# A change to a kernel

A Trainium2 kernel in raw Bass. Each change is traced through the code before it is run; then its result is given, and at the end why.

## The inputs

From the reference program:

~~~python
kernel_name = 'mk_xattn_ffn_d1_seqx_r4_f7fc60'
~~~

The reference program's inputs, by name, type and shape:

~~~text
x: float32 [4, 1024, 256]
ctx_768: float32 [4, 154, 192]
L0_xattn_Wq: float32 [256, 1024]
L0_xattn_Wk: float32 [192, 1024]
L0_xattn_Wv: float32 [192, 1024]
L0_xattn_Wo: float32 [1024, 256]
L0_xattn_bo: float32 [256]
L0_ffn_w_gate: float32 [704, 256]
L0_ffn_w_up: float32 [704, 256]
L0_ffn_w_down: float32 [256, 704]
~~~

## The kernel

This version passes the check below.

~~~python
from contextlib import ExitStack
import concourse.bass as bass
from concourse import mybir
ALU = mybir.AluOpType
ACT = mybir.ActivationFunctionType
AX_X = mybir.AxisListType.X
F32 = mybir.dt.float32
F32R = mybir.dt.float32r
U32 = mybir.dt.uint32
P = 128
BLOCK = 16
EPS = 1e-5
EXPONENT = 0x7F800000
STEP = 1.5 * 2.0**22
TIES_DOWN = 1.0 - 2.0**-22
LEAST_SCALE = 1e-12
def xattn_ffn_kernel(nc: bass.Bass, x, ctx_768, Wq, Wk, Wv, Wo, bo, w_gate, w_up, w_down, out):
    NB, N, C = x.shape
    _, M, CC = ctx_768.shape
    INNER = Wq.shape[1]
    F = w_gate.shape[0]
    D = 64
    H = INNER // D
    SCALE = float(D) ** -0.5
    KT = C // P
    PAIRS = H // 2
    GROUPS = H // 4
    TILES = NB * N // P
    TPB = N // P
    SLOTS = PAIRS
    UM = 2 * M
    GM = 4 * M
    LAST = GM - 4 * P
    GAP = 3 * P - UM
    VG = GM + GAP
    FT = -(-F // P)
    FP = FT * P
    Q = 4
    QF = F // Q
    CTX_T = -(-NB * M // P)
    assert KT == 2 and CC == P + 64 and 4 * P < GM <= 5 * P and 2 * P < UM < 3 * P and H % 4 == 0 and F % (Q * BLOCK) == 0
    x_rows = x.rearrange("b n c -> (b n) c")
    out_rows = out.rearrange("b n c -> (b n) c")
    ctx_rows = ctx_768.rearrange("b m c -> (b m) c")
    with ExitStack() as stack:
        def sb(name, shape, dt=F32):
            return stack.enter_context(nc.sbuf_tensor(name, shape, dt))
        def sem(name):
            return stack.enter_context(nc.semaphore(name))
        ident = sb("ident", [P, P])
        pow_arg = sb("pow_arg", [P, 1])
        bo_all = sb("bo_all", [P, C])
        Wk_sb = sb("Wk_sb", [P, 2, INNER])
        Wv_sb = sb("Wv_sb", [P, 2, INNER])
        Wo_sb = sb("Wo_sb", [P, PAIRS, C])
        WqT = sb("WqT", [P, PAIRS, C])
        ctxT = sb("ctxT", [P, 2, NB * M])
        WGU = sb("WGU", [P, KT, 2, 2, F], F32R)
        WD = sb("WD", [P, FT, 2 * C], F32R)
        A_sb = sb("A_sb", [P, PAIRS, 2, KT, UM], F32R)
        B_sb = sb("B_sb", [P, GROUPS * 5, 2 * C], F32R)
        xa = [sb(f"xa{i}", [P, C]) for i in range(2)]
        xr = [sb(f"xr{i}", [P, C]) for i in range(2)]
        xln1 = sb("xln1", [P, C])
        xT = [[sb(f"xT_{n}{i}", [P, KT, P], F32R) for n in ("hi", "lo")] for i in range(2)]
        probs = sb("probs", [P, GROUPS * VG])
        pT = [[sb(f"pT_{n}{i}", [P, 3, P], F32R) for n in ("hi", "lo")] for i in range(2)]
        negmax = sb("negmax", [P, H])
        sums = sb("sums", [P, H])
        rsum = sb("rsum", [P, H])
        st1, mv1, ve1, rs1 = sb("st1", [P, 6]), sb("mv1", [P, 2]), sb("ve1", [P, 1]), sb("rs1", [P, 1])
        st2, mv2, ve2, rs2 = sb("st2", [P, 6]), sb("mv2", [P, 2]), sb("ve2", [P, 1]), sb("rs2", [P, 1])
        x1 = [sb(f"x1_{i}", [P, C]) for i in range(2)]
        xln2 = sb("xln2", [P, C])
        xn, xc = sb("xn", [P, C]), sb("xc", [P, C])
        xam, xsc, xri = (sb(n, [P, C // BLOCK]) for n in ("xam", "xsc", "xri"))
        xqT = [sb(f"xqT_{n}", [P, KT, P], F32R) for n in ("hi", "lo")]
        eh = sb("eh", [P, F])
        gu = sb("gu", [P, Q, 2, QF])
        hn, hc = sb("hn", [P, FP]), sb("hc", [P, F])
        ham, hsc, hri = (sb(n, [P, F // BLOCK]) for n in ("ham", "hsc", "hri"))
        hqT = [sb(f"hqT_{n}", [P, FT, P], F32R) for n in ("hi", "lo")]
        y = [sb(f"y{i}", [P, C]) for i in range(2)]
        weights = probs[:, 0:H * M]
        heads = weights.rearrange("p (h m) -> p h m", h=H)
        KT_sb = probs[:, 0:PAIRS * M].rearrange("p (u m) -> p u m", u=PAIRS)
        VT_sb = probs[:, :]
        Wq_sb = probs[:, 0:KT * INNER].rearrange("p (k n) -> p k n", k=KT)
        room = probs[:, KT * INNER:]
        ROOM = room.shape[1] // CC
        assert 0 < ROOM < CTX_T - 1 and (CTX_T - ROOM) * CC <= F
        def ctx_block(r):
            return room[:, r * CC:(r + 1) * CC] if r < ROOM else hc[:, (r - ROOM) * CC:(r - ROOM + 1) * CC]
        VT_HALF = GROUPS // 2 * VG
        assert PAIRS * M <= VT_HALF
        raw = [eh[:, :], gu[:, 0:2, :, :].rearrange("p q i n -> p (q i n)")]
        def bank(name):
            return stack.enter_context(nc.psum_tensor(name, [P, 512], F32))
        ring = [bank(f"ring{i}") for i in range(4)]
        ps_s = ring[0:2]
        ps_t = ring[2:4]
        ps_o = bank("ps_o")
        ps_g = bank("ps_g")
        ps_m = bank("ps_m")
        ps_d = bank("ps_d")
        ld_ctx, ld_w, ld_wq, ld_bo = sem("ld_ctx"), sem("ld_w"), sem("ld_wq"), sem("ld_bo")
        ld_raw = [sem("ld_raw0"), sem("ld_raw1")]
        ld_xa = [sem("ld_xa0"), sem("ld_xa1")]
        ld_xr = [sem("ld_xr0"), sem("ld_xr1")]
        st_y = [sem("st_y0"), sem("st_y1")]
        wpad_v, ident_p, pow_p, ctxpad_v, vz_v, hpad_p = (
            sem(n) for n in ("wpad_v", "ident_p", "pow_p", "ctxpad_v", "vz_v", "hpad_p"))
        pre_mm, pre_ev = sem("pre_mm"), sem("pre_ev")
        raw_v, raw_p, raw_mm, raw_hi, raw_lo = (sem(n) for n in ("raw_v", "raw_p", "raw_mm", "raw_hi", "raw_lo"))
        k_mm, v_mm, k_ev, v_ev = sem("k_mm"), sem("v_mm"), sem("k_ev"), sem("v_ev")
        ab_mm, ab_hi, ab_lo = sem("ab_mm"), sem("ab_hi"), sem("ab_lo")
        ln1_v, ln1_p, xln1_v = sem("ln1_v"), sem("ln1_p"), sem("xln1_v")
        xT_mm, xT_hi, xT_lo = sem("xT_mm"), sem("xT_hi"), sem("xT_lo")
        s_mm, max_v, exp_a, rsum_v, norm_p = (sem(n) for n in ("s_mm", "max_v", "exp_a", "rsum_v", "norm_p"))
        t_mm, pT_hi, pT_lo, o_mm = sem("t_mm"), sem("pT_hi"), sem("pT_lo"), sem("o_mm")
        xr_p, x1_v, ln2_v, ln2_p, xln2_v = (sem(n) for n in ("xr_p", "x1_v", "ln2_v", "ln2_p", "xln2_v"))
        xq_v, xq_p, xqT_mm, xqT_hi, xqT_lo = (sem(n) for n in ("xq_v", "xq_p", "xqT_mm", "xqT_hi", "xqT_lo"))
        gu_mm, gu_a, gu_p, e_a, ri_v, h_v = (sem(n) for n in ("gu_mm", "gu_a", "gu_p", "e_a", "ri_v", "h_v"))
        hq_v, hq_p, hqT_mm, hqT_hi, hqT_lo = (sem(n) for n in ("hq_v", "hq_p", "hqT_mm", "hqT_hi", "hqT_lo"))
        d_mm, y_a, y_v = sem("d_mm"), sem("y_a"), sem("y_v")
        block = stack.enter_context(nc.Block())
        def some(count):
            return not isinstance(count, int) or count > 0
        def schedule(eng, batch, step):
            every, early, late = range(SLOTS), range(SLOTS // 2), range(SLOTS // 2, SLOTS)
            batch(0)
            for t in range(4):
                step(t // 2, t % 2, every, True, t >= 1, t >= 2, t >= 3, 0 if t == 0 else None)
            with eng.Fori(2, TPB // 2) as pair:
                step(pair, 0, every)
                step(pair, 1, every)
            with eng.Fori(1, NB) as b:
                step(b * (TPB // 2), 0, early, own=False)
                batch(b)
                step(b * (TPB // 2), 0, early, before=False, gate=False, down=False, first=b)
                step(b * (TPB // 2), 0, late)
                step(b * (TPB // 2), 1, every)
                with eng.Fori(1, TPB // 2) as j:
                    step(b * (TPB // 2) + j, 0, every)
                    step(b * (TPB // 2) + j, 1, every)
            step(TILES // 2, 0, every, own=False)
            step(TILES // 2, 1, every, own=False, before=False)
            step(TILES // 2 + 1, 0, every, own=False, before=False, gate=False)
        CHUNKS = FT + C // P
        RAW_N = [2 * C] * FT + [F] * (C // P)
        RAW_T = [0]
        for c in range(CHUNKS):
            RAW_T.append(RAW_T[-1] + (1 if c < FT else 2))
        RAW_LD = [16 * (2 if c < FT else 1) for c in range(CHUNKS)]
        STAGES, PERIOD = 5, 3
        BATCH_PLACE = {1 + 3 * i: i for i in range(9)}
        STEP_PLACE = {(i // SLOTS, i % SLOTS): 9 + i for i in range(2 * SLOTS + 1)}
        assert max(STEP_PLACE.values()) == PERIOD * (CHUNKS - 1) + STAGES - 1
        def turns(turn, place, stages):
            for c in range(CHUNKS):
                if place is not None and place - PERIOD * c in stages:
                    turn(c, place - PERIOD * c)
        def batch_turn(turn, b, n):
            if isinstance(b, int) and b == 0:
                turns(turn, BATCH_PLACE.get(n), range(STAGES))
        def step_turn(turn, t, k, stages=range(STAGES)):
            if isinstance(t, int):
                turns(turn, STEP_PLACE.get((t, k)), stages)
        KV = PAIRS // 2
        A_JOBS = PAIRS * KT
        B_ORDER = [(g, j) for top in range(GROUPS - 1, 0, -2) for g, j in
                   ((top, 0), (top, 2), (top - 1, 0), (top - 1, 2), (top - 1, 4))]
        AB = A_JOBS + len(B_ORDER)
        V_AT = KV + A_JOBS
        B_AT = V_AT + KV
        def ab_bank(n):
            return ring[(KV + n if n < A_JOBS else B_AT + n - A_JOBS) % 4]
        def ab_dst(n, part):
            if n < A_JOBS:
                up, k, s = n // 4, n // 2 % 2, n % 2
                return A_sb[:, 2 * up:2 * up + 2, part, k, s * M:(s + 1) * M], M
            g, j = B_ORDER[n - A_JOBS]
            at = 5 * g + j
            two_blocks = slice(at, at + 2) if j < 4 else slice(at, at + 6, 5)
            return B_sb[:, two_blocks, part * C:(part + 1) * C], C
        def ab_src(n, width):
            return ab_bank(n)[:, 0:2 * width].rearrange("p (i m) -> p i m", i=2)
        def blocks(u):
            return 3 if u % 2 else 2
        def b_at(u, j):
            return 5 * (u // 2) + 2 * (u % 2) + j
        def rows_of(u, j):
            return LAST if u % 2 and j == 2 else P
        def two(ap, step):
            return ap.rearrange("p (i m) -> p i m", m=M) if ap.shape[1] == 2 * M else \
                bass.AP(ap.tensor, ap.offset, [ap.ap[0], [step, 2], [1, M]])
        def parts(ps, n):
            return ps[:, 0:n * P].rearrange("p (k n) -> p k n", n=P)
        def raw_dst(c, r, part):
            if c < FT:
                rows = min(P, F - c * P)
                dst = WGU[:, :, part, :, c * P:c * P + rows].rearrange("p k g n -> p g k n")
                return dst, ps_m[:, :].rearrange("p (g k n) -> p g k n", g=2, k=KT)[:, :, :, 0:rows]
            o = part * C + (c - FT) * P
            return WD[:, 3 * r:3 * r + 3, o:o + P], parts(ps_m, 3)
        @block.sync
        def _(sp):
            full = CTX_T - 1
            sp.dma_start(room[:, 0:ROOM * CC].rearrange("p (r c) -> p r c", r=ROOM),
                         ctx_rows[0:ROOM * P, :].rearrange("(r p) c -> p r c", p=P)).then_inc(ld_ctx, 16)
            sp.dma_start(hc[:, 0:(full - ROOM) * CC].rearrange("p (r c) -> p r c", c=CC),
                         ctx_rows[ROOM * P:full * P, :].rearrange("(r p) c -> p r c", p=P)).then_inc(ld_ctx, 16)
            sp.dma_start(ctx_block(full)[0:NB * M - full * P, :], ctx_rows[full * P:, :]).then_inc(ld_ctx, 16)
            sp.dma_start(Wq_sb, Wq.rearrange("(k p) n -> p k n", p=P)).then_inc(ld_wq, 16)
            for w_sb, w in ((Wk_sb, Wk), (Wv_sb, Wv)):
                sp.dma_start(w_sb[:, 0, :], w[0:P, :]).then_inc(ld_w, 16)
                sp.dma_start(w_sb[0:CC - P, 1, :], w[P:CC, :]).then_inc(ld_w, 16)
            def load_xa(par, rows):
                sp.dma_start(xa[par][:, :], x_rows[rows, :]).then_inc(ld_xa[par], 16)
            def load_xr(par, rows):
                sp.dma_start(xr[par][:, :], x_rows[rows, :]).then_inc(ld_xr[par], 16)
            load_xa(0, bass.ts(0, P))
            sp.dma_start(Wo_sb[:, :, :], Wo.rearrange("(q p) n -> p q n", p=P)).then_inc(ld_w, 16)
            load_xa(1, bass.ts(1, P))
            for c in range(CHUNKS):
                if c >= 2:
                    sp.wait_ge(raw_p, 4 * (c - 2) + 1)
                if c < FT:
                    rows = min(P, F - c * P)
                    for i, w in enumerate((w_gate, w_up)):
                        sp.dma_start(raw[c % 2][0:rows, i * C:(i + 1) * C], w[c * P:c * P + rows, :])\
                          .then_inc(ld_raw[c % 2], 16)
                else:
                    sp.dma_start(raw[c % 2][:, :], w_down[(c - FT) * P:(c - FT + 1) * P, :])\
                      .then_inc(ld_raw[c % 2], 16)
                if c == 2:
                    sp.dma_start(bo_all[:, :], bo.rearrange("(a n) -> a n", a=1).to_broadcast([P, C]))\
                      .then_inc(ld_bo, 16)
                    load_xr(0, bass.ts(0, P))
                    load_xr(1, bass.ts(1, P))
            def store(pair, par):
                t = 2 * pair + par
                sp.wait_ge(y_v, t + 1)
                sp.dma_start(out_rows[bass.ts(t, P), :], y[par][:, :]).then_inc(st_y[par], 16)
            def tile_io(pair, par, stores):
                t = 2 * pair + par
                sp.wait_ge(xln1_v, t - 1)
                load_xa(par, bass.ts(t, P))
                sp.wait_ge(x1_v, t - 1)
                load_xr(par, bass.ts(t, P))
                if stores:
                    store(pair - 2, par)
            tile_io(1, 0, False)
            tile_io(1, 1, False)
            with sp.Fori(2, TILES // 2) as pair:
                tile_io(pair, 0, True)
                tile_io(pair, 1, True)
            sp.wait_ge(xln1_v, TILES - 1)
            load_xa(0, bass.ts(0, P))
            for t in range(TILES - 4, TILES):
                store(t // 2, t % 2)
            for par in range(2):
                sp.wait_ge(st_y[par], 16 * (TILES // 2))
        @block.gpsimd
        def _(pool):
            pool.memset(ident[:, :], 0.0).then_inc(ident_p, 1)
            pool.wait_ge(ident_p, 1)
            pool.affine_select(out=ident[:, :], in_=ident[:, :], compare_op=ALU.not_equal, fill=1.0,
                               base=0, pattern=[[-1, P]], channel_multiplier=1).then_inc(ident_p, 1)
            pool.memset(pow_arg[:, :], -0.5).then_inc(pow_p, 1)
            pool.memset(hn[:, F:FP], 0.0).then_inc(hpad_p, 1)
            def divide(v, src, ri, ready, done):
                pool.wait_ge(*ready)
                b = src.rearrange("p (b k) -> p b k", k=BLOCK)
                pool.tensor_tensor(v.rearrange("p (b k) -> p b k", k=BLOCK), b,
                                   ri.unsqueeze(2).to_broadcast(list(b.shape)), ALU.mult).then_inc(done, 1)
            def fp4(v, c, scale, done, before, ready, stages=range(3)):
                b = v.rearrange("p (b k) -> p b k", k=BLOCK)
                for i in stages:
                    if i == 0:
                        pool.wait_ge(*ready)
                        pool.tensor_tensor(v, v, c, ALU.add).then_inc(done, 1)
                    else:
                        pool.wait_ge(done, before + i)
                    if i == 1:
                        pool.tensor_tensor(v, v, c, ALU.subtract).then_inc(done, 1)
                    if i == 2:
                        pool.tensor_tensor(b, b, scale.unsqueeze(2).to_broadcast(list(b.shape)), ALU.mult)\
                            .then_inc(done, 1)
            def rstd(ve, rs, ready, done):
                pool.wait_ge(*ready)
                pool.tensor_tensor(rs[:, :], ve[:, :], pow_arg[:, :], ALU.pow).then_inc(done, 1)
            pool.wait_ge(pow_p, 1)
            rstd(ve1, rs1, (ln1_v, 4), ln1_p)
            def turn(c, stage):
                n = RAW_N[c]
                if stage == 0:
                    if c >= 1:
                        pool.wait_ge(raw_mm, RAW_T[c])
                    divide(hn[:, 0:n], raw[c % 2][:, 0:n], hri[:, 0:n // BLOCK], (raw_v, 6 * c + 4), raw_p)
                if stage == 1:
                    fp4(hn[:, 0:n], hc[:, 0:n], hsc[:, 0:n // BLOCK], raw_p, 4 * c + 1, (raw_v, 6 * c + 6))
            def batch(b):
                for n in range(AB):
                    batch_turn(turn, b, n)
            def normalise(t, u):
                pool.wait_ge(rsum_v, PAIRS * t + u + 1)
                unit = heads[:, 2 * u:2 * u + 2, :]
                pool.tensor_tensor(unit, unit, rsum[:, 2 * u:2 * u + 2].unsqueeze(2)
                                   .to_broadcast([P, 2, M]), ALU.mult).then_inc(norm_p, 1)
            def quantise_hidden(n, stages):
                fp4(hn[:, 0:F], hc[:, :], hsc[:, :], hq_p, 3 * n, (hq_v, 7 * n + 7), stages)
            def step(pair, par, slots, own=True, before=True, gate=True, down=True, first=None):
                t = 2 * pair + par
                e, f, d = t - 1, t - 2, t - 3
                for k in slots:
                    if before and k == 0:
                        normalise(e, PAIRS - 1)
                    if own and k >= 1:
                        normalise(t, k - 1)
                    step_turn(turn, t, k)
                    if own and k == 1:
                        rstd(ve1, rs1, (ln1_v, 4 * t + 8), ln1_p)
                    if gate and 2 <= k < Q + 2:
                        q = k - 2
                        pool.wait_ge(gu_a, 2 * (Q * f + q + 1))
                        pool.tensor_tensor(gu[:, q, 0, :], gu[:, q, 0, :], gu[:, q, 1, :], ALU.mult).then_inc(gu_p, 1)
                    if down and k == 1:
                        quantise_hidden(d, (0,))
                    if down and k == 2:
                        quantise_hidden(d, (1, 2))
                    if own and k == 3:
                        pool.wait_ge(ld_xr[par], 16 * (pair + 1))
                        if isinstance(t, int) and t == 0:
                            pool.wait_ge(ld_bo, 16)
                        pool.tensor_tensor(xr[par][:, :], xr[par][:, :], bo_all[:, :], ALU.add).then_inc(xr_p, 1)
                    if before and k == 4:
                        rstd(ve2, rs2, (ln2_v, 4 * e + 4), ln2_p)
                    if before and k == 6:
                        if some(e):
                            pool.wait_ge(xqT_mm, e)
                        divide(xn[:, :], xln2[:, :], xri[:, :], (xq_v, 6 * e + 4), xq_p)
                    if before and k == 7:
                        fp4(xn[:, :], xc[:, :], xsc[:, :], xq_p, 4 * e + 1, (xq_v, 6 * e + 6))
            schedule(pool, batch, step)
        @block.scalar
        def _(act):
            def hi_part(dst, src, ready, done):
                act.wait_ge(*ready)
                act.activation(dst, src, ACT.Copy).then_inc(done, 1)
            act.wait_ge(ctxpad_v, 1)
            for r in range(CTX_T):
                rows = min(P, NB * M - r * P)
                act.wait_ge(pre_mm, r + 1)
                act.activation(ctxT[:, 0, r * P:r * P + rows], ring[r % 4][:, 0:rows], ACT.Copy)
                act.activation(ctxT[0:CC - P, 1, r * P:r * P + rows], ring[r % 4][0:CC - P, P:P + rows], ACT.Copy)\
                   .then_inc(pre_ev, 1)
            for p in range(PAIRS):
                act.wait_ge(pre_mm, CTX_T + p + 1)
                act.activation(WqT[:, p, :], ring[(CTX_T + p) % 4][:, 0:C], ACT.Copy, scale=SCALE).then_inc(pre_ev, 1)
            hi_part(xT[0][0][:, :, :], parts(ps_m, KT), (xT_mm, 1), xT_hi)
            def turn(c, stage):
                n = RAW_T[c] + stage - 3
                if stage >= 3 and n < RAW_T[c + 1]:
                    hi_part(*raw_dst(c, stage - 3, 0), (raw_mm, n + 1), raw_hi)
            def batch(b):
                for n in range(AB):
                    if n == A_JOBS:
                        for j in range(KV):
                            act.wait_ge(v_mm, KV * b + j + 1)
                            act.wait_ge(vz_v, 2 * b + (1 if j < KV // 2 else 2))
                            src = ring[(V_AT + j) % 4][:, 0:2 * M].rearrange("p (i m) -> p i m", i=2)
                            group = VT_sb[:, (GROUPS - 1 - j) * VG:(GROUPS - j) * VG]
                            for s in range(2):
                                dst = group[64 * s:64 * s + 64, s * M:s * M + 3 * P + M]
                                ins = act.activation(two(dst, 3 * P), src[64 * s:64 * s + 64, :, :], ACT.Copy)
                            ins.then_inc(v_ev, 1)
                    batch_turn(turn, b, n)
                    dst, width = ab_dst(n, 0)
                    hi_part(dst, ab_src(n, width), (ab_mm, AB * b + n + 1), ab_hi)
            def weights_hi(t, u):
                if some(PAIRS * t + u - 1):
                    act.wait_ge(o_mm, PAIRS * t + u - 1)
                hi_part(pT[u % 2][0][:, 0:blocks(u), :], parts(ps_t[u % 2], blocks(u)),
                        (t_mm, PAIRS * t + u + 1), pT_hi)
            def step(pair, par, slots, own=True, before=True, gate=True, down=True, first=None):
                t = 2 * pair + par
                e, f, d = t - 1, t - 2, t - 3
                for k in slots:
                    if own:
                        step_turn(turn, t, k, (3, 4))
                    if before and k < 3:
                        weights_hi(e, k + PAIRS - 3)
                    if own and k >= 3:
                        weights_hi(t, k - 3)
                    if gate and k == 1:
                        hi_part(xqT[0][:, :, :], parts(ps_m, KT), (xqT_mm, f + 1), xqT_hi)
                    if down and k in (4, 5):
                        r = k - 4
                        hi_part(hqT[0][:, 3 * r:3 * r + 3, :], parts(ps_m, 3), (hqT_mm, 2 * d + r + 1), hqT_hi)
                    if own and k == 6:
                        hi_part(xT[1 - par][0][:, :, :], parts(ps_m, KT), (xT_mm, t + 2), xT_hi)
                    if gate and 2 <= k < Q + 2:
                        q = k - 2
                        quarter = slice(q * QF, (q + 1) * QF)
                        if q == 0 and not some(f):
                            act.wait_ge(raw_p, 4 * CHUNKS)
                        elif q == 0:
                            act.wait_ge(hq_v, 7 * f - 2)
                        act.wait_ge(gu_mm, Q * f + q + 1)
                        act.activation(eh[:, quarter], ps_g[:, 0:QF], ACT.Exp, scale=-1.0).then_inc(gu_a, 1)
                        act.activation(gu[:, q, :, :], ps_g[:, 0:2 * QF].rearrange("p (i n) -> p i n", i=2), ACT.Copy)\
                            .then_inc(gu_a, 1)
                        act.wait_ge(gu_a, 2 * Q * f + 2 * q + 1)
                        act.activation(eh[:, quarter], eh[:, quarter], ACT.Copy, bias=1.0).then_inc(e_a, 1)
                    if own:
                        act.wait_ge(max_v, PAIRS * t + k + 1)
                        for s in range(2):
                            h = 2 * k + s
                            ins = act.activation(heads[:, h, :], ps_s[k % 2][:, s * M:(s + 1) * M], ACT.Exp,
                                                 bias=negmax[:, h:h + 1], accum_out=sums[:, h:h + 1])
                        ins.then_inc(exp_a, 1)
                    if down and k == 3:
                        at = pair - 2 + par
                        act.wait_ge(x1_v, d + 1)
                        if some(at):
                            act.wait_ge(st_y[1 - par], 16 * at)
                        act.activation(y[1 - par][:, :], x1[1 - par][:, :], ACT.Copy).then_inc(y_a, 1)
            schedule(act, batch, step)
        @block.vector
        def _(dve):
            def lo_part(dst, src, hi, ready, done):
                dve.wait_ge(*ready)
                dve.tensor_tensor(dst, src, hi.bitcast(F32), ALU.subtract).then_inc(done, 1)
            def stats(src, st, mv, ve, ready, v, before):
                dve.wait_ge(*ready)
                dve.bn_stats(st[:, :], src).then_inc(v, 1)
                dve.wait_ge(v, before + 1)
                dve.memset(ve[:, :], EPS).then_inc(v, 1)
                dve.bn_aggr(mv[:, :], st[:, :]).then_inc(v, 1)
                dve.wait_ge(v, before + 3)
                dve.tensor_tensor(ve[:, :], mv[:, 1:2], ve[:, :], ALU.add).then_inc(v, 1)
            def normalise(dst, src, mv, rs, done):
                dve.tensor_scalar(dst, src, mv[:, 0:1], rs[:, 0:1], ALU.subtract, ALU.mult).then_inc(done, 1)
            def fp4_scales(src, am, sc, ri, v, before):
                dve.tensor_reduce(am, src.rearrange("p (b k) -> p b k", k=BLOCK), AX_X, ALU.max,
                                  apply_absolute_value=True).then_inc(v, 1)
                dve.wait_ge(v, before + 1)
                dve.tensor_scalar(sc, am, 1.0 / 6.0, LEAST_SCALE, ALU.mult, ALU.max).then_inc(v, 1)
                dve.wait_ge(v, before + 2)
                dve.reciprocal(ri, sc).then_inc(v, 1)
                dve.wait_ge(v, before + 3)
                dve.tensor_scalar(ri, ri, TIES_DOWN, None, ALU.mult).then_inc(v, 1)
            def fp4_steps(n_, c, ready, v, before):
                dve.wait_ge(*ready)
                dve.tensor_scalar(c.bitcast(U32), n_.bitcast(U32), EXPONENT, None, ALU.bitwise_and).then_inc(v, 1)
                dve.wait_ge(v, before + 5)
                dve.tensor_scalar(c, c, STEP, STEP, ALU.mult, ALU.max).then_inc(v, 1)
            dve.memset(ctxT[CC - P:P, 1, :], 0.0).then_inc(ctxpad_v, 1)
            dve.memset(Wk_sb[CC - P:P, 1, :], 0.0).then_inc(wpad_v, 1)
            dve.memset(Wv_sb[CC - P:P, 1, :], 0.0).then_inc(wpad_v, 1)
            stats(xa[0][:, :], st1, mv1, ve1, (ld_xa[0], 16), ln1_v, 0)
            dve.wait_ge(ln1_p, 1)
            normalise(xln1[:, :], xa[0][:, :], mv1, rs1, xln1_v)
            lo_part(xT[0][1][:, :, :], parts(ps_m, KT), xT[0][0][:, :, :], (xT_hi, 1), xT_lo)
            def turn(c, stage):
                at = RAW_T[c] + stage - 3
                if stage >= 3 and at < RAW_T[c + 1]:
                    (hi, src), (lo, _) = raw_dst(c, stage - 3, 0), raw_dst(c, stage - 3, 1)
                    lo_part(lo, src, hi, (raw_hi, at + 1), raw_lo)
                n = RAW_N[c]
                nb = n // BLOCK
                if stage == 0:
                    dve.wait_ge(ld_raw[c % 2], sum(RAW_LD[c % 2:c + 1:2]))
                    if c >= 1:
                        dve.wait_ge(raw_p, 4 * c)
                    fp4_scales(raw[c % 2][:, 0:n], ham[:, 0:nb], hsc[:, 0:nb], hri[:, 0:nb], raw_v, 6 * c)
                if stage == 1:
                    fp4_steps(hn[:, 0:n], hc[:, 0:n], (raw_p, 4 * c + 1), raw_v, 6 * c)
            def batch(b):
                for j in range(KV):
                    dve.wait_ge(k_mm, KV * b + j + 1)
                    dve.tensor_copy(KT_sb[:, 2 * j:2 * j + 2, :], ring[j % 4][:, 0:2 * M]
                                    .rearrange("p (i m) -> p i m", i=2)).then_inc(k_ev, 1)
                dve.memset(VT_sb[:, VT_HALF:2 * VT_HALF], 0.0).then_inc(vz_v, 1)
                for n in range(AB):
                    if n == A_JOBS:
                        dve.memset(VT_sb[:, 0:VT_HALF], 0.0).then_inc(vz_v, 1)
                    batch_turn(turn, b, n)
                    (hi, width), (lo, _) = ab_dst(n, 0), ab_dst(n, 1)
                    lo_part(lo, ab_src(n, width), hi, (ab_hi, AB * b + n + 1), ab_lo)
            def weights_lo(t, u):
                n = blocks(u)
                lo_part(pT[u % 2][1][:, 0:n, :], parts(ps_t[u % 2], n), pT[u % 2][0][:, 0:n, :],
                        (pT_hi, PAIRS * t + u + 1), pT_lo)
            def invert_sums(t, u):
                dve.wait_ge(exp_a, PAIRS * t + u + 1)
                dve.reciprocal(rsum[:, 2 * u:2 * u + 2], sums[:, 2 * u:2 * u + 2]).then_inc(rsum_v, 1)
            def invert_gate(n, q):
                quarter = slice(q * QF, (q + 1) * QF)
                dve.wait_ge(e_a, Q * n + q + 1)
                dve.reciprocal(eh[:, quarter], eh[:, quarter]).then_inc(ri_v, 1)
            def hidden(n, q):
                quarter = slice(q * QF, (q + 1) * QF)
                dve.wait_ge(ri_v, Q * n + q + 1)
                dve.wait_ge(gu_p, Q * n + q + 1)
                dve.tensor_tensor(eh[:, quarter], gu[:, q, 0, :], eh[:, quarter], ALU.mult).then_inc(h_v, 1)
            def step(pair, par, slots, own=True, before=True, gate=True, down=True, first=None):
                t = 2 * pair + par
                e, f, d = t - 1, t - 2, t - 3
                for k in slots:
                    if own:
                        step_turn(turn, t, k, (3, 4))
                    if before and k == 0:
                        invert_sums(e, PAIRS - 1)
                    if own and k >= 1:
                        invert_sums(t, k - 1)
                    if before and k < 3:
                        weights_lo(e, k + PAIRS - 3)
                    if own and k >= 3:
                        weights_lo(t, k - 3)
                    if gate and k == 1:
                        lo_part(xqT[1][:, :, :], parts(ps_m, KT), xqT[0][:, :, :], (xqT_hi, f + 1), xqT_lo)
                    if down and k in (4, 5):
                        r = k - 4
                        lo_part(hqT[1][:, 3 * r:3 * r + 3, :], parts(ps_m, 3), hqT[0][:, 3 * r:3 * r + 3, :],
                                (hqT_hi, 2 * d + r + 1), hqT_lo)
                    if own:
                        dve.wait_ge(s_mm, PAIRS * t + k + 1)
                        dve.tensor_reduce(negmax[:, 2 * k:2 * k + 2],
                                          ps_s[k % 2][:, 0:UM].rearrange("p (h m) -> p h m", h=2),
                                          AX_X, ALU.max, negate=True).then_inc(max_v, 1)
                    if before and k == 4:
                        dve.wait_ge(o_mm, PAIRS * (e + 1))
                        dve.wait_ge(xr_p, e + 1)
                        if some(d + 1):
                            dve.wait_ge(y_a, d + 1)
                        x1_, xr_ = x1[1 - par][:, :], xr[1 - par][:, :]
                        dve.tensor_tensor(x1_, xr_, ps_o[:, 0:C], ALU.add).then_inc(x1_v, 1)
                        stats(x1_, st2, mv2, ve2, (x1_v, e + 1), ln2_v, 4 * e)
                    step_turn(turn, t, k, (0, 1))
                    if down and k == 0:
                        dve.wait_ge(hq_v, 7 * d + 4)
                        if some(d):
                            dve.wait_ge(hqT_mm, 2 * d)
                        dve.tensor_tensor(hn[:, 0:F].rearrange("p (b k) -> p b k", k=BLOCK),
                                          eh[:, :].rearrange("p (b k) -> p b k", k=BLOCK),
                                          hri[:, :].unsqueeze(2).to_broadcast([P, F // BLOCK, BLOCK]), ALU.mult)\
                            .then_inc(hq_v, 1)
                        fp4_steps(hn[:, 0:F], hc[:, :], (hq_v, 7 * d + 5), hq_v, 7 * d + 1)
                    if own and k == 1:
                        stats(xa[1 - par][:, :], st1, mv1, ve1, (ld_xa[1 - par], 16 * (pair + 1 + par)),
                              ln1_v, 4 * t + 4)
                    if own and k == 2:
                        dve.wait_ge(ln1_p, t + 2)
                        dve.wait_ge(xT_mm, t + 1)
                        normalise(xln1[:, :], xa[1 - par][:, :], mv1, rs1, xln1_v)
                    if before and k == 5:
                        dve.wait_ge(ln2_p, e + 1)
                        normalise(xln2[:, :], x1[1 - par][:, :], mv2, rs2, xln2_v)
                        dve.wait_ge(xln2_v, e + 1)
                        if some(e):
                            dve.wait_ge(xq_p, 4 * e)
                        fp4_scales(xln2[:, :], xam[:, :], xsc[:, :], xri[:, :], xq_v, 6 * e)
                    if own and k == 6:
                        lo_part(xT[1 - par][1][:, :, :], parts(ps_m, KT), xT[1 - par][0][:, :, :],
                                (xT_hi, t + 2), xT_lo)
                    if before and k == 6:
                        fp4_steps(xn[:, :], xc[:, :], (xq_p, 4 * e + 1), xq_v, 6 * e)
                    if gate and k == 7:
                        dve.wait_ge(h_v, Q * (f + 1))
                        if some(f):
                            dve.wait_ge(hq_p, 3 * f)
                        fp4_scales(eh[:, :], ham[:, :], hsc[:, :], hri[:, :], hq_v, 7 * f)
                    if gate and 3 <= k < Q + 3:
                        hidden(f, k - 3)
                    if gate and 2 <= k < Q + 2:
                        invert_gate(f, k - 2)
                    if down and k == 7:
                        y_ = y[1 - par][:, :]
                        dve.wait_ge(d_mm, d + 1)
                        dve.wait_ge(y_a, d + 1)
                        dve.tensor_tensor(y_, y_, ps_d[:, 0:C], ALU.add).then_inc(y_v, 1)
            schedule(dve, batch, step)
        @block.tensor
        def _(pe):
            last_m = [None]
            def m_free(otherwise, mine):
                wait = last_m[0] or otherwise
                if wait:
                    pe.wait_ge(*wait)
                last_m[0] = mine if isinstance(mine[1], int) else None
            def transposes(src, n, done):
                for j in range(n):
                    ins = pe.transpose(ps_m[:, j * P:(j + 1) * P], src[:, j * P:(j + 1) * P], ident[:, :])
                ins.then_inc(done, 1)
            pe.wait_ge(ident_p, 2)
            pe.wait_ge(ld_ctx, 48)
            for r in range(CTX_T):
                rows = min(P, NB * M - r * P)
                if r >= 4:
                    pe.wait_ge(pre_ev, r - 3)
                pe.transpose(ring[r % 4][:, 0:rows], ctx_block(r)[0:rows, 0:P], ident[0:rows, 0:rows])
                pe.transpose(ring[r % 4][0:CC - P, P:P + rows], ctx_block(r)[0:rows, P:CC], ident[0:rows, 0:rows])\
                  .then_inc(pre_mm, 1)
            pe.wait_ge(ld_wq, 16)
            for p in range(PAIRS):
                n = CTX_T + p
                pe.wait_ge(pre_ev, n - 3)
                for k in range(KT):
                    ins = pe.transpose(ring[n % 4][:, k * P:(k + 1) * P], Wq_sb[:, k, p * P:(p + 1) * P], ident[:, :])
                ins.then_inc(pre_mm, 1)
            pe.wait_ge(xln1_v, 1)
            m_free(None, (xT_lo, 1))
            transposes(xln1, KT, xT_mm)
            def turn(c, stage):
                n = RAW_T[c] + stage - 2
                if stage >= 2 and n < RAW_T[c + 1]:
                    if stage == 2:
                        pe.wait_ge(raw_p, 4 * c + 4)
                    if c == 0:
                        pe.wait_ge(hpad_p, 1)
                    m_free(None, (raw_lo, n + 1))
                    transposes(hn if stage == 2 else hn[:, 3 * P:6 * P], 4 if c < FT else 3, raw_mm)
            def batch(b):
                if isinstance(b, int):
                    pe.wait_ge(pre_ev, CTX_T + PAIRS)
                    pe.wait_ge(ld_w, 80)
                    pe.wait_ge(wpad_v, 2)
                else:
                    pe.wait_ge(exp_a, PAIRS * TPB * b)
                    pe.wait_ge(pT_lo, PAIRS * TPB * b)
                def project(n, w, pairs, done):
                    for i, p in enumerate(pairs):
                        for k in range(2):
                            ins = pe.matmul(ring[n % 4][:, i * M:(i + 1) * M], w[:, k, p * P:(p + 1) * P],
                                            ctxT[:, k, bass.ts(b, M)], start=(k == 0), stop=(k == 1))
                    ins.then_inc(done, 1)
                for n in range(KV):
                    project(n, Wk_sb, (2 * n, 2 * n + 1), k_mm)
                pe.wait_ge(k_ev, KV * (b + 1))
                for n in range(A_JOBS):
                    batch_turn(turn, b, n)
                    if n >= 4:
                        pe.wait_ge(ab_lo, AB * b + n - 3)
                    up, k, s = n // 4, n // 2 % 2, n % 2
                    for i in range(2):
                        u = 2 * up + i
                        ins = pe.matmul(ab_bank(n)[:, i * M:(i + 1) * M], WqT[64 * s:64 * s + 64, u, k * P:(k + 1) * P],
                                        KT_sb[64 * s:64 * s + 64, u, :], start=True, stop=True)
                    ins.then_inc(ab_mm, 1)
                for n in range(KV):
                    pe.wait_ge(ab_lo, AB * b + A_JOBS - 3 + n)
                    g = GROUPS - 1 - n
                    project(V_AT + n, Wv_sb, (2 * g, 2 * g + 1), v_mm)
                for n in range(A_JOBS, AB):
                    batch_turn(turn, b, n)
                    m = n - A_JOBS
                    if m < KV:
                        pe.wait_ge(v_ev, KV * b + m + 1)
                    else:
                        pe.wait_ge(ab_lo, AB * b + n - 3)
                    g, j = B_ORDER[m]
                    for i in range(2):
                        gg, jj = (g, j + i) if j < 4 else (g + i, 4)
                        at = gg * VG + jj * P + (GAP if jj > 2 else 0)
                        rows = P if jj < 4 else LAST
                        pair = 2 * gg + (jj > 2)
                        ins = pe.matmul(ab_bank(n)[0:rows, i * C:(i + 1) * C], VT_sb[:, at:at + rows], Wo_sb[:, pair, :],
                                        start=True, stop=(jj != 2))
                        if jj == 2:
                            at = gg * VG + 3 * P - (UM - 2 * P)
                            ins = pe.matmul(ab_bank(n)[0:rows, i * C:(i + 1) * C], VT_sb[:, at:at + rows],
                                            Wo_sb[:, pair + 1, :], start=False, stop=True)
                    ins.then_inc(ab_mm, 1)
            def scores(t, par, u):
                if u == 0:
                    pe.wait_ge(xT_lo, t + 1)
                if some(PAIRS * t + u - 1):
                    pe.wait_ge(exp_a, PAIRS * t + u - 1)
                hi, lo = xT[par]
                terms = [(x_, a, k) for k in range(KT) for x_, a in ((hi, 0), (hi, 1), (lo, 0))]
                for i, (x_, a, k) in enumerate(terms):
                    ins = pe.matmul(ps_s[u % 2][:, 0:UM], x_[:, k, :], A_sb[:, u, a, k, :],
                                    start=(i == 0), stop=(i == len(terms) - 1))
                ins.then_inc(s_mm, 1)
            def turn_probs(t, u):
                pe.wait_ge(norm_p, PAIRS * t + u + 1)
                if some(PAIRS * t + u - 1):
                    pe.wait_ge(pT_lo, PAIRS * t + u - 1)
                for j in range(blocks(u)):
                    at, rows = u // 2 * GM + (2 * (u % 2) + j) * P, rows_of(u, j)
                    ins = pe.transpose(ps_t[u % 2][0:rows, j * P:(j + 1) * P], weights[:, at:at + rows], ident[:, :])
                ins.then_inc(t_mm, 1)
            def attend(t, u):
                pe.wait_ge(pT_lo, PAIRS * t + u + 1)
                if u == 0 and some(t):
                    pe.wait_ge(x1_v, t)
                for j in range(blocks(u)):
                    rows = rows_of(u, j)
                    w = B_sb[0:rows, b_at(u, j), :]
                    hi, lo = pT[u % 2][0][0:rows], pT[u % 2][1][0:rows]
                    first, last = u == 0 and j == 0, u == PAIRS - 1 and j == blocks(u) - 1
                    pe.matmul(ps_o[:, 0:C], lo[:, j, :], w[:, 0:C], start=first, stop=False)
                    pe.matmul(ps_o[:, 0:C], hi[:, j, :], w[:, C:2 * C], start=False, stop=False)
                    ins = pe.matmul(ps_o[:, 0:C], hi[:, j, :], w[:, 0:C], start=False, stop=last)
                ins.then_inc(o_mm, 1)
            def gate_up(f, q):
                if q == 0:
                    pe.wait_ge(xqT_lo, f + 1)
                if some(Q * f + q):
                    pe.wait_ge(gu_a, 2 * (Q * f + q))
                hi, lo = xqT
                terms = [(x_, a, k) for k in range(KT) for x_, a in ((hi, 0), (hi, 1), (lo, 0))]
                for i, (x_, a, k) in enumerate(terms):
                    ins = pe.matmul(ps_g[:, 0:2 * QF], x_[:, k, :], WGU[:, k, a, :, q * QF:(q + 1) * QF],
                                    start=(i == 0), stop=(i == len(terms) - 1))
                ins.then_inc(gu_mm, 1)
            def down_product(d):
                pe.wait_ge(hqT_lo, 2 * d + 2)
                if some(d):
                    pe.wait_ge(y_v, d)
                hi, lo = hqT
                for j in range(FT):
                    w = WD[:, j, :]
                    pe.matmul(ps_d[:, 0:C], lo[:, j, :], w[:, 0:C], start=(j == 0), stop=False)
                    pe.matmul(ps_d[:, 0:C], hi[:, j, :], w[:, C:2 * C], start=False, stop=False)
                    ins = pe.matmul(ps_d[:, 0:C], hi[:, j, :], w[:, 0:C], start=False, stop=(j == FT - 1))
                ins.then_inc(d_mm, 1)
            def step(pair, par, slots, own=True, before=True, gate=True, down=True, first=None):
                t = 2 * pair + par
                e, f, d = t - 1, t - 2, t - 3
                for k in slots:
                    if own:
                        if first is not None and k == 0:
                            pe.wait_ge(ab_lo, AB * (first + 1))
                        scores(t, par, k)
                    if before and k < 2:
                        turn_probs(e, k + PAIRS - 2)
                    if own and k >= 2:
                        turn_probs(t, k - 2)
                    step_turn(turn, t, k)
                    if before and k < 4:
                        attend(e, k + PAIRS - 4)
                    if own and k >= 4:
                        attend(t, k - 4)
                    if gate and k == 0:
                        pe.wait_ge(xq_p, 4 * f + 4)
                        m_free((xT_lo, t + 1), (xqT_lo, f + 1))
                        transposes(xn, KT, xqT_mm)
                    if gate and isinstance(f, int) and f == 0 and k == 1:
                        pe.wait_ge(raw_lo, RAW_T[-1])
                    if gate and 1 <= k <= Q:
                        gate_up(f, k - 1)
                    if down and k in (3, 4):
                        r = k - 3
                        if r == 0:
                            pe.wait_ge(hq_p, 3 * d + 3)
                        m_free((xqT_lo, e) if r == 0 else (hqT_lo, 2 * d + 1), (hqT_lo, 2 * d + r + 1))
                        transposes(hn[:, 3 * r * P:3 * (r + 1) * P], 3, hqT_mm)
                    if own and k == 5:
                        pe.wait_ge(xln1_v, t + 2)
                        m_free((hqT_lo, 2 * d + 2), (xT_lo, t + 2))
                        transposes(xln1, KT, xT_mm)
                    if down and k == 6:
                        down_product(d)
            schedule(pe, batch, step)
            assert last_m[0] is not None
_INS = ['x', 'ctx_768', 'L0_xattn_Wq', 'L0_xattn_Wk', 'L0_xattn_Wv', 'L0_xattn_Wo', 'L0_xattn_bo',
        'L0_ffn_w_gate', 'L0_ffn_w_up', 'L0_ffn_w_down']
_OUTS = [((4, 1024, 256), 'float32')]
def kernel(**inputs):
    import numpy as _np
    import concourse.bacc as _bacc
    from concourse import mybir as _mybir
    from concourse.bass_utils import run_bass_kernel_spmd as _run
    nc = _bacc.Bacc("TRN2", target_bir_lowering=False, num_devices=1)
    arrays, args = {}, []
    for name in _INS:
        a = _np.ascontiguousarray(inputs[name])
        arrays[f"in_{name}_dram"] = a
        args.append(nc.dram_tensor(f"in_{name}_dram", a.shape, _mybir.dt.from_np(a.dtype), kind="ExternalInput").ap())
    for i, (shape, dtype) in enumerate(_OUTS):
        dt = _mybir.dt.from_np(_np.dtype(dtype))
        args.append(nc.dram_tensor(f"out_{i}_dram", shape, dt, kind="ExternalOutput").ap())
    xattn_ffn_kernel(nc, *args)
    r = _run(nc, [arrays], core_ids=[0])
    return r.results[0]["out_0_dram"]
~~~

## The check

Each version is built for the chip and then run in the instruction-level simulator with its race detector on. The run must end, and the outputs must be finite and agree with the reference within bounds. A version can fail by a data race, a semaphore race, a deadlock, NaN or inf, wrong values, a read of memory that it has not written, or a refusal by the build. The simulator fills memory that was never written with NaN and refuses most reads of bytes that still belong to an earlier tile.

## Change 1, to the kernel above

~~~diff
--- before.py
+++ after.py
@@ -319,7 +319,7 @@
                     if own and k >= 1:
                         normalise(t, k - 1)
                     step_turn(turn, t, k)
-                    if own and k == 1:
+                    if own and k == 2:
                         rstd(ve1, rs1, (ln1_v, 4 * t + 8), ln1_p)
                     if gate and 2 <= k < Q + 2:
                         q = k - 2
@@ -547,11 +547,12 @@
                                           eh[:, :].rearrange("p (b k) -> p b k", k=BLOCK),
                                           hri[:, :].unsqueeze(2).to_broadcast([P, F // BLOCK, BLOCK]), ALU.mult)\
                             .then_inc(hq_v, 1)
+                    if down and k == 1:
                         fp4_steps(hn[:, 0:F], hc[:, :], (hq_v, 7 * d + 5), hq_v, 7 * d + 1)
-                    if own and k == 1:
+                    if own and k == 2:
                         stats(xa[1 - par][:, :], st1, mv1, ve1, (ld_xa[1 - par], 16 * (pair + 1 + par)),
                               ln1_v, 4 * t + 4)
-                    if own and k == 2:
+                    if own and k == 3:
                         dve.wait_ge(ln1_p, t + 2)
                         dve.wait_ge(xT_mm, t + 1)
                         normalise(xln1[:, :], xa[1 - par][:, :], mv1, rs1, xln1_v)
@@ -567,7 +568,7 @@
                                 (xT_hi, t + 2), xT_lo)
                     if before and k == 6:
                         fp4_steps(xn[:, :], xc[:, :], (xq_p, 4 * e + 1), xq_v, 6 * e)
-                    if gate and k == 7:
+                    if gate and k == 6:
                         dve.wait_ge(h_v, Q * (f + 1))
                         if some(f):
                             dve.wait_ge(hq_p, 3 * f)
~~~

### Trace

1. The diff, in order.
   - Pool `step`: `rstd(ve1, rs1, (ln1_v, 4 * t + 8), ln1_p)` moves from slot k=1 to k=2; it touches `ve1`, `rs1`, `ln1_v`, `ln1_p`.
   - Vector `step`: `fp4_steps(hn..., hc..., (hq_v, 7 * d + 5), ...)` moves from the `down and k == 0` body to `down and k == 1`; it touches `hn`, `hc`, `hq_v`.
   - Vector `stats(xa...)` moves from k=1 to k=2, and the `xln1` normalise from k=2 to k=3; they touch `st1`, `mv1`, `ve1`, `xln1`, `ln1_v`, `xln1_v`.
   - Vector `fp4_scales(eh...)` moves from `gate and k == 7` to `gate and k == 6`; it touches `eh`, `ham`, `hsc`, `hri`, `h_v`, `hq_v`.

2. The rstd chain, tile t=0. Does each wait still have an earlier producer? Vector at k=2 raises `ln1_v` from 4 to 8; Pool at k=2 waits for `4*0+8 = 8` and raises `ln1_p` to 2; Vector at k=3 waits `ln1_p >= 2` and `xT_mm >= 1`. PE needs `xln1_v >= t + 2 = 2` only at k=5. Before Pool's k=2 wait it needs `rsum_v` from `invert_sums(t, 1)`, which Vector issues at k=2 ahead of the stats. Vector at slot 3 still needs `s_mm` and `exp_a` for slots up to 3, and PE's `scores` for those slots wait only on `exp_a` of earlier units. No circle arises in this group.

3. Buffers of that chain. `ve1` is rewritten by `stats` at k=2 after Vector passed `dve.wait_ge(ln1_p, t + 1)` in the preceding tile, so Pool's read of it has completed. `rs1` is rewritten by Pool only after the next `ln1_v` count. That count comes from Vector instructions behind the normalise that read `rs1`; the relation of those instructions is the same as before the move. `xa` is reloaded by sync only after `sp.wait_ge(xln1_v, t - 1)`, the normalise's own increment.

4. The split `fp4_steps`, d=0 at t=3. The multiplication at k=0 is the fifth `hq_v` increment, 7d+5 = 5. At k=1 `fp4_steps` waits for 5 and gives 6 and 7. Pool's `quantise_hidden(d, (0,))` at k=1 waits `7 * n + 7 = 7`. Could Vector be stopped before it by something Pool gives later? Between the two stand slot 1's `invert_sums(t, 0)`, `weights_lo`, the `xqT` low part and the reduction. They need `exp_a`, `pT_hi`, `xqT_hi` and `s_mm`. For the attention part Pool's `normalise(t, 0)` at k=1 precedes its `hq_v` wait in program order. This move closes with that order.

5. The last hunk, `fp4_scales(eh...)`. Its first line is `dve.wait_ge(h_v, Q * (f + 1))`, with Q=4. Who increments `h_v`? Only `hidden(n, q)` does: `...ALU.mult).then_inc(h_v, 1)`, on the Vector queue itself. It runs under `if gate and 3 <= k < Q + 3: hidden(f, k - 3)`, that is k=3, 4, 5, 6 for q=0, 1, 2, 3.

6. Where does each stand in the body of slot k=6? The text order is `lo_part(xT...)`, `fp4_steps(xn...)`, then `if gate and k == 6: dve.wait_ge(h_v, ...)`, and only after it `if gate and 3 <= k < Q + 3: hidden(f, k - 3)`. So q=3 is issued after the wait.

7. First trip with gate: `schedule` gives `gate = t >= 2`, so t=2, f=0. Slots 3, 4 and 5 raise `h_v` to 1, 2 and 3. At k=6 the wait asks for 4. The fourth increment is in the same queue, behind the wait. The Trainium skill's PSUM page states that the VectorE queue is strict FIFO, so nothing can pull it forward. In the old text the wait came at k=7, after q=3 had been issued at k=6.

8. A middle trip, f=10: the value before is 4·10+3 = 43 and the wait is for 44; the same. The split first step of a batch reaches k=6 only in the `late` call, with gate on, in the same order. No engine but Vector touches `h_v`, so no other queue can meet it.

9. Does anything fail before t=2, k=6? Tiles 0 and 1 have gate and down off, so only the moves of steps 2 and 3 act there, and those closed. The `fp4_steps` move first acts at t=3, which is never reached. Once Vector stops, Act, PE and Pool run out of `max_v`, `rsum_v` and `pT_lo`, and sync waits for `xln1_v` and `y_v`.

10. Weighing: the self-wait on `h_v` is certain on every schedule and is met first, at tile 2, slot 6; no operand changed shape or memory. The forecast is that the run stops in a deadlock with Vector waiting for `h_v >= 4` at 3.

Verdict before the run: it deadlocks (chance of passing: 2 in 100).

### Result

The version deadlocked.

~~~text
DeadlockException: Deadlock detected!
simulate(): machine quiescent with 25 timeline(s) still parked — deadlock:
  core 0 I-112: parked on SemWait { wait: SyncWait { sync_type: semaphore, id: 148, ant_name: Some("x1_v"), wait_mode: sem_ge_reg, wait_value: None, wait_reg: Some("SP_tmp_101") }, receive_overhead_ns: 0 }
  core 0 I-1407: parked on SemWait { wait: SyncWait { sync_type: semaphore, id: 139, ant_name: Some("max_v"), wait_mode: sem_ge_imm, wait_value: Some(24), wait_reg: None }, receive_overhead_ns: 8 }
  core 0 I-3025: parked on SemWait { wait: SyncWait { sync_type: semaphore, id: 162, ant_name: Some("h_v"), wait_mode: sem_ge_imm, wait_value: Some(4), wait_reg: None }, receive_overhead_ns: 7 }
  core 0 I-327: parked on SemWait { wait: SyncWait { sync_type: semaphore, id: 141, ant_name: Some("rsum_v"), wait_mode: sem_ge_imm, wait_value: Some(23), wait_reg: None }, receive_overhead_ns: 35 }
[cut]
~~~

## Trying a fix

Steps 5 to 7 found it: Vector is parked on `h_v` at 4, Q * (f + 1) for f=0, ahead of its own `hidden(0, 3)`. `max_v` 24 and `rsum_v` 23 are followers from tile 2, slot 7. Issuing `hidden` before `fp4_scales` keeps slot 6.

~~~diff
--- before.py
+++ after.py
@@ -569,4 +569,6 @@
                     if before and k == 6:
                         fp4_steps(xn[:, :], xc[:, :], (xq_p, 4 * e + 1), xq_v, 6 * e)
+                    if gate and 3 <= k < Q + 3:
+                        hidden(f, k - 3)
                     if gate and k == 6:
                         dve.wait_ge(h_v, Q * (f + 1))
@@ -574,6 +576,4 @@
                             dve.wait_ge(hq_p, 3 * f)
                         fp4_scales(eh[:, :], ham[:, :], hsc[:, :], hri[:, :], hq_v, 7 * f)
-                    if gate and 3 <= k < Q + 3:
-                        hidden(f, k - 3)
                     if gate and 2 <= k < Q + 2:
                         invert_gate(f, k - 2)
~~~

At slot 6 the fourth `h_v` increment now precedes its wait, and its inputs come from slot 5. The `hq_p` wait for 3 * f needs only Pool's slot 2. The remaining risk is the split `fp4_steps`, first reached at tile 3: Pool's wait for 7 * d + 7 meets Vector's slot 1, and Activation's wait for 7 * f - 2 counts increments that the later ones follow. No count or buffer changes, so a pass is expected. Chance of passing: 93 in 100.

The patched version passed the check.

The pass confirms that putting `hidden(f, 3)` before the `h_v` wait cures the fault: the fourth increment reaches the queue first, and `fp4_scales` stays in slot 6. No wait is added, and no part of the change is given up. This time the run passes through the split `fp4_steps` from tile 3 on, though no hunk was tested alone. The patched version was not run on a chip.

## Why change 1 failed

The rule is that a queue executing in order cannot pass a wait that only its own later instruction satisfies. The code gives the order, and the Trainium skill's PSUM page gives VectorE as strict FIFO. Before the change the distance of one slot protected these lines, whatever their text order within a slot. A chip would hang too (not run).

The trace in hindsight. The forecast of a deadlock was right. Steps 5 to 7 decided it, and the passing run bears them out.

Step 9 is false in "sync waits for `xln1_v` and `y_v`": tile 2's slot 3 already brings `xln1_v` to 4, and the message parks sync on `x1_v`, by the code at t = 4, where it needs 3 and Vector has given 2. Its "`pT_lo`" for PE is false too: by the code PE stops at `turn_probs(2, 6)`, on `norm_p` 23 (that line of the message is cut).

Step 2 is false in "wait only on `exp_a`": at u = 0 `scores` also waits on `xT_lo`, t + 1, and in a batch's first step on `ab_lo`; earlier work supplies both.

The failing run passed the moved `rstd`, `stats` and normalise up to tile 2, slot 6, which fits steps 2 and 3 that far. It never reached the moved `fp4_steps` of step 4. The patched version keeps all these moves and runs to the end, which fits steps 2 to 4 for the whole kernel.

To carry over. When a wait moves earlier on an in-order engine, or an increment of its semaphore moves later, list every increment of its semaphore and check, by slot and by text order within the slot, that the last one needed is not issued behind the wait on that same engine.
